# Second feed-forward product computed token-major, with its scale moved to the vector engine and the turn-back transposes removed

A Trainium2 kernel in raw Bass, reviewed for correctness before it was run.

## The reference

~~~python
import numpy as np
import jax
import jax.numpy as jnp
def _softmax(x, axis=-1):
    return jax.nn.softmax(x, axis=axis)
def _gelu(x):
    return jax.nn.gelu(x, approximate=True)
def _silu(x):
    return jax.nn.silu(x)
def _sigmoid(x):
    return jax.nn.sigmoid(x)
def _layernorm(x, axis=-1, eps=1e-05):
    m = jnp.mean(x, axis=axis, keepdims=True)
    v = jnp.var(x, axis=axis, keepdims=True)
    return (x - m) / jnp.sqrt(v + eps)
def _scatter_add(tgt, idx, src, axis=0):
    return tgt.at[idx].add(src)
def _segment_sum(src, seg, n):
    return jax.ops.segment_sum(src, seg, n)
kernel_name = 'mk_seq_preln_d1_jaxref_r4_96f8ed'
def setup_inputs(seed: int=0):
    np.random.seed(seed)
    _w = jnp.asarray
    def _L0_attn_setup():
        import jax, jax.numpy as jnp
        import numpy as np
        B, T, D = (2, 512, 256)
        H = 16
        HD = D // H
        WINDOW = 128
        N_GLOBAL = 1
        SCALE = 1.0 / np.sqrt(HD)
        def _attend_mask(T):
            idx = jnp.arange(T)
            dist = jnp.abs(idx[:, None] - idx[None, :])
            attend = dist <= WINDOW
            glb = idx < N_GLOBAL
            attend = attend | glb[:, None] | glb[None, :]
            return attend
        key = jax.random.key(seed)
        ks = jax.random.split(key, 5)
        scale_w = 1.0 / np.sqrt(D)
        return {'x': jax.random.normal(ks[0], (B, T, D), dtype=jnp.float32), 'Wq': jax.random.normal(ks[1], (D, D), dtype=jnp.float32) * scale_w, 'Wk': jax.random.normal(ks[2], (D, D), dtype=jnp.float32) * scale_w, 'Wv': jax.random.normal(ks[3], (D, D), dtype=jnp.float32) * scale_w, 'Wo': jax.random.normal(ks[4], (D, D), dtype=jnp.float32) * scale_w}
    _L0_attn_in = _L0_attn_setup()
    def _L0_ffn_setup():
        import jax, jax.numpy as jnp
        import numpy as np
        def _bitlinear(x, w_latent):
            scale = jax.lax.stop_gradient(jnp.clip(jnp.mean(jnp.abs(w_latent), axis=1, keepdims=True), 1e-05, None))
            tern = jnp.clip(jnp.round(w_latent / scale), -1.0, 1.0)
            w = w_latent + jax.lax.stop_gradient(tern - w_latent)
            return x @ (w * scale).T
        key = jax.random.key(seed)
        ks = jax.random.split(key, 6)
        dim, hidden, rank = (256, 1024, 16)
        B, S = (4, 1024)
        x = jax.random.normal(ks[0], (B, S, dim), dtype=jnp.float32)
        w_fc = 0.02 * jax.random.normal(ks[1], (hidden, dim), dtype=jnp.float32)
        w_proj = 0.02 * jax.random.normal(ks[2], (dim, hidden), dtype=jnp.float32)
        u = 0.02 * jax.random.normal(ks[3], (hidden, rank), dtype=jnp.float32)
        v = 0.02 * jax.random.normal(ks[4], (rank, dim), dtype=jnp.float32)
        fast_b = jax.random.normal(ks[5], (rank, rank), dtype=jnp.float32)
        gate = jnp.float32(0.05)
        return {'x': x, 'fast_b': fast_b, 'w_fc': w_fc, 'w_proj': w_proj, 'u': u, 'v': v, 'gate': gate}
    _L0_ffn_in = _L0_ffn_setup()
    _d = {'L0_attn_x': _L0_attn_in['x'], 'L0_attn_Wq': _L0_attn_in['Wq'], 'L0_attn_Wk': _L0_attn_in['Wk'], 'L0_attn_Wv': _L0_attn_in['Wv'], 'L0_attn_Wo': _L0_attn_in['Wo'], 'L0_ffn_fast_b': _L0_ffn_in['fast_b'], 'L0_ffn_w_fc': _L0_ffn_in['w_fc'], 'L0_ffn_w_proj': _L0_ffn_in['w_proj'], 'L0_ffn_u': _L0_ffn_in['u'], 'L0_ffn_v': _L0_ffn_in['v'], 'L0_ffn_gate': _L0_ffn_in['gate']}
    _x0 = _d['L0_attn_x']
    _d['L0_attn_x'] = jax.random.normal(jax.random.fold_in(jax.random.key(seed), 1), (4, 2048, 256), dtype=_x0.dtype)
    del _x0
    return _d
def reference(L0_attn_x, L0_attn_Wq, L0_attn_Wk, L0_attn_Wv, L0_attn_Wo, L0_ffn_fast_b, L0_ffn_w_fc, L0_ffn_w_proj, L0_ffn_u, L0_ffn_v, L0_ffn_gate):
    def _L0_attn_ref(x, Wq, Wk, Wv, Wo):
        import jax, jax.numpy as jnp
        import numpy as np
        B, T, D = (2, 512, 256)
        H = 16
        HD = D // H
        WINDOW = 128
        N_GLOBAL = 1
        SCALE = 1.0 / np.sqrt(HD)
        def _attend_mask(T):
            idx = jnp.arange(T)
            dist = jnp.abs(idx[:, None] - idx[None, :])
            attend = dist <= WINDOW
            glb = idx < N_GLOBAL
            attend = attend | glb[:, None] | glb[None, :]
            return attend
        Bb, Tt, Dd = x.shape
        q = (x @ Wq.T).reshape(Bb, Tt, H, HD).transpose(0, 2, 1, 3)
        k = (x @ Wk.T).reshape(Bb, Tt, H, HD).transpose(0, 2, 1, 3)
        v = (x @ Wv.T).reshape(Bb, Tt, H, HD).transpose(0, 2, 1, 3)
        attend = _attend_mask(Tt)
        logits = jnp.einsum('bhqd,bhkd->bhqk', q, k) * SCALE
        logits = jnp.where(attend[None, None, :, :], logits, -jnp.inf)
        weights = jax.nn.softmax(logits, axis=-1)
        weights = jnp.nan_to_num(weights)
        out = jnp.einsum('bhqk,bhkd->bhqd', weights, v)
        out = out.transpose(0, 2, 1, 3).reshape(Bb, Tt, Dd)
        return out @ Wo.T
    def _L0_ffn_ref(x, fast_b, w_fc, w_proj, u, v, gate):
        import jax, jax.numpy as jnp
        import numpy as np
        def _bitlinear(x, w_latent):
            scale = jax.lax.stop_gradient(jnp.clip(jnp.mean(jnp.abs(w_latent), axis=1, keepdims=True), 1e-05, None))
            tern = jnp.clip(jnp.round(w_latent / scale), -1.0, 1.0)
            w = w_latent + jax.lax.stop_gradient(tern - w_latent)
            return x @ (w * scale).T
        h = _bitlinear(x, w_fc) + gate * (x @ v.T @ fast_b.T @ u.T)
        r = jnp.maximum(h, 0.0)
        return _bitlinear(r * r, w_proj)
    x = L0_attn_x
    x = x + _L0_attn_ref(_layernorm(x, axis=-1), L0_attn_Wq, L0_attn_Wk, L0_attn_Wv, L0_attn_Wo)
    x = x + _L0_ffn_ref(_layernorm(x, axis=-1), L0_ffn_fast_b, L0_ffn_w_fc, L0_ffn_w_proj, L0_ffn_u, L0_ffn_v, L0_ffn_gate)
    return x
_drawn_inputs = setup_inputs
def setup_inputs(seed=0):
    import zlib
    import numpy as np
    out = dict(_drawn_inputs(seed))
    spreads = {}
    factors = {'L0_ffn_fast_b': 8.0, 'L0_ffn_u': 8.0, 'L0_ffn_v': 8.0}
    for name, (base, spread) in spreads.items():
        noise = np.random.default_rng([zlib.crc32(name.encode()), seed]).standard_normal(out[name].shape)
        drawn = base * np.exp(spread * noise) if base else spread * noise
        out[name] = jnp.asarray(drawn.astype(out[name].dtype))
    for name, factor in factors.items():
        out[name] = (out[name] * factor).astype(out[name].dtype)
    return out
~~~

## The kernel before

This version passed the check below.

Parts that the change does not touch are left out, as marked.

~~~python
from contextlib import ExitStack
import numpy as np
import concourse.bass as bass
from concourse import mybir
ACT = mybir.ActivationFunctionType
ALU = mybir.AluOpType
AX = mybir.AxisListType
F32 = mybir.dt.float32
F32R = mybir.dt.float32r
BF16 = mybir.dt.bfloat16
P = 128
B, T, D = 4, 2048, 256
H, HD = 16, 16
HID = 1024
RANK = 16
MH = HID // P
N = B * T
KT = D // P
GT = 512
TB = GT // P
G = N // GT
GB = T // GT
VW = HD + 1
VROW = H * VW
EPS = 1e-5
QSCALE = 1.0 / float(np.sqrt(HD))
NEG = -3.0e38
ROUND = 4
DMA = 16
HIGH, MID, LOW = 0, 1, 2
PLACE = ({LOW: 0, MID: 1, HIGH: 2}, {HIGH: 0, MID: 1, LOW: 2})
SLOTS = 6
SINGLES = ((MID, HIGH, HIGH), (HIGH, MID, HIGH))
SLOT_ROWS = SLOTS * HD
SHIFT_ROWS = 3
NQ = 4
UPG = H // NQ
UNITS = G * UPG
UPB = GB * UPG
P0_BUFS = 2 * UPG
WIN = GT + 2 * P
# ... lines 42 to 79 left out
class Norm:
    STEPS = 9
    def __init__(self, nc, ctx, name):
        def sb(n, shape):
            return ctx.enter_context(nc.sbuf_tensor(f"{name}_{n}", shape, F32))
# ... lines 85 to 92 left out
        self.s_step = ctx.enter_context(nc.semaphore(f"{name}_step"))
        self.s_sd = ctx.enter_context(nc.semaphore(f"{name}_sd"))
        self.s_back = ctx.enter_context(nc.semaphore(f"{name}_back"))
# ... lines 96 to 137 left out
def stage_project(nc, x, weights, qk_dram, kf_dram, va_dram):
    with ExitStack() as ctx:
        def sb(name, shape, dt=F32):
            return ctx.enter_context(nc.sbuf_tensor(f"p_{name}", shape, dt))
        def sem(name):
            return ctx.enter_context(nc.semaphore(f"p_{name}"))
# ... lines 144 to 155 left out
        banks = [ctx.enter_context(nc.psum_tensor(f"p_bank{i}", [P, GT], F32)) for i in range(8)]
# ... lines 157 to 166 left out
        STORES = 2 * KT + 2
        x_v = x.rearrange("b (g t p) d -> (b g) p t d", t=TB, p=P)
        LN, LT, LP = 1, 2, 3
# ... lines 170 to 250 left out
        def _(act):
            for w in range(3):
                act.wait_ge(s_wt, w + 1)
                act.activation(wt_hi[:, w].rearrange("p k n -> p (k n)"), banks[w][:], ACT.Copy).then_inc(s_whi, 1)
            def mid(q, u):
                act.wait_ge(s_rest, q.g * 4 + u + 1)
                act.activation(parts[:, q.par, u, PLACE[u // KT][MID], :], rest[:, u, :], ACT.Copy).then_inc(s_mid, 1)
            def body(at):
                q = at(LP)
                if q:
                    wait(act, s_out[q.par], q.half * DMA * STORES)
                for u in range(2 * KT):
                    if q:
# ... lines 264 to 266 left out
                        act.activation(parts[:, q.par, u, PLACE[u // KT][HIGH], :], qk_bank[u][:], ACT.Copy,
                                       scale=QSCALE if u < KT else 1.0).then_inc(s_high, 1)
                    if u == KT and (t := at(LT)):
                        wait(act, s_v, (t.g - 2) * 2 + 2)
                        for k in range(KT):
                            act.wait_ge(s_t, t.g * KT + k + 1)
                            act.activation(xt_hi[:, t.par, k, :], t_bank[k][:], ACT.Copy).then_inc(s_hi, 1)
                    if q and u:
                        mid(q, u - 1)
# ... lines 276 to 290 left out
        def _(dve):
# ... lines 292 to 297 left out
            def body(at):
                q = at(LP)
                for u in range(2 * KT):
                    if q:
                        dve.wait_ge(s_high, q.g * 4 + u + 1)
                        wait(dve, s_low, (q.g - 1) * 4 + u + 1)
                        dve.scalar_tensor_tensor(out=rest[:, u, :], in0=qk_bank[u][:],
                                                 scalar=QSCALE if u < KT else 1.0,
                                                 in1=parts[:, q.par, u, PLACE[u // KT][HIGH], :],
                                                 op0=ALU.mult, op1=ALU.subtract).then_inc(s_rest, 1)
                    if u == KT and (t := at(LT)):
                        for k in range(KT):
                            dve.wait_ge(s_hi, t.g * KT + k + 1)
                            dve.tensor_tensor(xt_lo[:, t.par, k, :], t_bank[k][:],
                                              xt_hi[:, t.par, k, :].bitcast(F32), ALU.subtract).then_inc(s_lo, 1)
                    if u == 1 and (t := at(LN)):
                        dve.wait_ge(s_x[t.ring], (t.turn + 1) * DMA)
                        norm.front(dve, xb[:, t.ring], t)
                if q := at(LN):
# ... lines 317 to 347 left out
SCORE_TILES = ((0, 0, 1, 0, 3), (0, 3, -1, 0, 1),
               (1, 0, 0, 0, 2), (1, 2, 3, 2, 2),
               (2, 0, 4, 3, 1), (2, 1, 2, 1, 3))
HEAD_COLS = 3 * GT
CUT_LOW = ((0, 1), (6, 1), (8, 2))
CUT_HIGH = ((2, 2), (5, 1), (11, 1))
SUM_ORDER = (1, 2, 0, 3, -1, 4)
CHUNK = 2 * GT
CHUNKS = NQ * HEAD_COLS // CHUNK
TILES = NQ * TB
TURN_OF_M, TURN_OF_S, TURN_BANKS = 3, TILES + 1, 3
TURN_OF_TILE = tuple(j if j < TURN_OF_M else j + 1 for j in range(TILES))
TILE_OF_TURN = {k: j for j, k in enumerate(TURN_OF_TILE)}
TURNS = TILES + 2
assert TURNS % TURN_BANKS == 0
L_KEY0, L_MAX, L_SHIFT, L_SCORE, L_SUM, L_OUT, L_STORE = 2, 3, 4, 6, 7, 8, 9
AFTER_TILE = (
# ... lines 365 to 370 left out
def stage_attend(nc, qk_dram, va_dram, o_dram):
    with ExitStack() as ctx:
        def sb(name, shape, dt=F32):
            return ctx.enter_context(nc.sbuf_tensor(f"a_{name}", shape, dt))
        def sem(name):
            return ctx.enter_context(nc.semaphore(f"a_{name}"))
# ... lines 377 to 400 left out
        score = [ctx.enter_context(nc.psum_tensor(f"a_score{i}", [P, CHUNK], F32)) for i in range(2)]
        sum_bank = ctx.enter_context(nc.psum_tensor("a_sum", [P, GT], F32))
        turn = [ctx.enter_context(nc.psum_tensor(f"a_turn{i}", [P, GT], F32)) for i in range(TURN_BANKS)]
# ... lines 404 to 418 left out
        LOADS = 2 * (1 + len(SINGLES[0]))
# ... lines 420 to 465 left out
        def _(pool):
# ... lines 467 to 478 left out
            for g in range(2):
                for q in range(UPG):
                    pool.memset(kw[g][q][SLOT_ROWS:rows, :, :], 1.0).then_inc(s_ones, 1)
                    pool.wait_ge(s_ones, g * UPG + q + 1)
            exp_turn = Turn(pool, s_exp, "exp_turn", CHUNKS // 2, CHUNKS // 2)
# ... lines 484 to 493 left out
            def body(at):
                if u := at(L_SCORE):
                    pool.wait_ge(s_p0, u.n + 1)
                    if u.gi == 0:
                        pool.tensor_tensor(p0[:, u.p0], p0[:, u.p0], gate0[:], ALU.mult).then_inc(s_gate, 1)
                        pool.wait_ge(s_gate, u.batch * UPG + u.hq + 1)
                        pool.wait_ge(s_v0[u.hq], (u.batch + 1) * DMA)
                    wait(pool, s_num, u.n - 3)
                    values = v0[:, u.hq * NQ * VW:(u.hq + 1) * NQ * VW].rearrange("p (h e) -> p h e", h=NQ)
                    pool.tensor_tensor(
                        t0[:, u.hq], values[:, :, 0:HD].unsqueeze(1).broadcast_to([P, TB, NQ, HD]),
                        p0[:, u.p0].rearrange("p h t -> p t h").unsqueeze(3).broadcast_to([P, TB, NQ, HD]),
                        ALU.mult).then_inc(s_t0, 1)
                if u := at(L_SHIFT):
                    pool.wait_ge(s_m_read, u.n + 1)
# ... lines 509 to 521 left out
                if u := at(L_STORE):
# ... lines 523 to 527 left out
                    pool.tensor_tensor(o, num[:, u.upar], rden[:, u.upar].unsqueeze(3).broadcast_to([P, TB, NQ, HD]),
                                       ALU.mult).then_inc(s_o, 1)
            march(pool, body, L_STORE)
        @block.tensor
        def _(pe):
            pe.wait_ge(s_init, 4)
            pe.wait_ge(s_pool, 2)
            def body(at):
# ... lines 536 to 567 left out
                def max_tile(j):
# ... lines 569 to 584 left out
                    pe.matmul(turn[k % TURN_BANKS][:, hi:hi + 1], lhs, k0[0:SLOT_ROWS, key:key + 1],
                              start=True, stop=True).then_inc(s_tile, 1)
                def score_bank(n):
                    if not us:
# ... lines 589 to 640 left out
        def _(act):
            def body(at):
                if u := at(L_STORE):
# ... lines 644 to 646 left out
                    act.activation(turned[:, u.upar],
                                   turn[TURN_OF_S % TURN_BANKS][:].rearrange("p (t h e) -> p t h e", t=TB, h=NQ)
                                   [:, :, :, 0:VW], ACT.Copy).then_inc(s_s_read, 1)
                if u := at(L_OUT):
                    act.wait_ge(s_sum, u.n + 1)
                    wait(act, s_s, u.n - 1)
                    act.activation(sums[:, u.upar, :], sum_bank[:], ACT.Copy).then_inc(s_sumout, 1)
                us, ud = at(L_SCORE), at(L_SHIFT)
                for c in range(CHUNKS):
# ... lines 656 to 666 left out
                    if ud and c == 3:
                        act.wait_ge(s_shift, ud.n * 3 + 1)
                        act.activation(shift[:, ud.upar, MID, :], rest[:], ACT.Copy).then_inc(s_shift, 1)
                    if ud and c == 1:
                        t_in = turn[TURN_OF_M % TURN_BANKS][0:TILES, 0:P]
# ... lines 672 to 674 left out
                        act.activation(shift[:, ud.upar, HIGH, :], t_in, ACT.Copy, scale=-1.0)
                        act.activation(neg[:], t_in, ACT.Copy, scale=-1.0).then_inc(s_m_read, 1)
            march(act, body, L_STORE)
        @block.vector
        def _(dve):
# ... lines 680 to 686 left out
            def body(at):
# ... lines 688 to 707 left out
                if uo:
                    wait(dve, s_o, uo.n - 1)
                    dve.wait_ge(s_s_read, uo.n + 1)
                    dve.tensor_tensor(den[:, uo.upar], turned[:, uo.upar, :, :, HD],
                                      p0[:, uo.p0].rearrange("p h t -> p t h"), ALU.add).then_inc(s_den, 1)
                if ux:
                    dve.wait_ge(s_tile_read, ux.n * TILES + TILES)
# ... lines 715 to 731 left out
class Weights:
    def __init__(self, nc, ctx):
        def sb(name, shape, dt=F32):
            return ctx.enter_context(nc.sbuf_tensor(f"w_{name}", shape, dt))
        self.ident = sb("ident", [P, P])
        self.wo_hi, self.wo_lo = sb("wo_hi", [P, KT, D], F32R), sb("wo_lo", [P, KT, D], F32R)
        self.w1_hi, self.w1_lo = sb("w1_hi", [P, KT, HID], F32R), sb("w1_lo", [P, KT, HID], F32R)
        self.w2_t = sb("w2_t", [P, MH, D], F32R)
        self.mag2 = sb("mag2", [P, KT])
def stage_row_zero(nc, qk_dram, kf_dram, va_dram, o_dram, wo, fast_b, w_fc, w_proj, u, v, gate, weights):
    CH = T // GT
    NB = T // P
    QR = 32
    RUN = 32
    with ExitStack() as ctx:
        def sb(name, shape, dt=F32):
            return ctx.enter_context(nc.sbuf_tensor(f"z_{name}", shape, dt))
        def sem(name):
            return ctx.enter_context(nc.semaphore(f"z_{name}"))
# ... lines 751 to 757 left out
        EARLY = B - 1
# ... lines 759 to 770 left out
        wo_in = sb("wo_in", [P, KT, D])
        w1_in = sb("w1_in", [P, MH, D])
        w1_low = sb("w1_low", [P, MH, D])
        w2_in = sb("w2_in", [P, KT, HID])
        w2_tern = sb("w2_tern", [P, KT, HID])
        mag1, half1, nhalf1 = sb("mag1", [P, MH]), sb("half1", [P, MH]), sb("nhalf1", [P, MH])
        half2, nhalf2 = sb("half2", [P, KT]), sb("nhalf2", [P, KT])
        u_in, u_t = sb("u_in", [P, MH, RANK]), sb("u_t", [P, P])
        u_m = sb("u_m", [P, MH, P])
        tile_of = sb("tile_of", [P, MH])
        fb_t = sb("fb_t", [RANK, RANK])
        fb_rep = sb("fb_rep", [RANK, MH, RANK])
        v_in = sb("v_in", [RANK, D])
        gate_c = sb("gate", [P, 1])
        low_v = sb("low_v", [P, D])
        ident, wo_hi, wo_lo, w1_hi, w1_lo, w2_t, mag2 = (
            weights.ident, weights.wo_hi, weights.wo_lo, weights.w1_hi, weights.w1_lo, weights.w2_t, weights.mag2)
        psum = ctx.enter_context(nc.psum_tensor("z_psum", [P, 8, GT], F32))
        banks = [psum[:, i, :] for i in range(8)]
        scores, turned, sums, total = psum[:, 0:4, :].rearrange("p a n -> p (a n)"), psum[:, 4:6, :], banks[6], banks[7]
        s_q, s_k, s_v, s_pool = sem("q"), sem("k"), [sem("v_first"), sem("v_last")], sem("pool")
        s_qd, s_sc, s_max, s_exp = sem("qd"), sem("sc"), sem("max"), sem("exp")
        s_turn, s_wt, s_sum, s_pick, s_tot, s_row, s_out = (
            sem("turn"), sem("wt"), sem("sum"), sem("pick"), sem("tot"), sem("row"), sem("out"))
        s_in, s_w1in, s_w2in, s_wpool = sem("weights_in"), sem("w1_in"), sem("w2_in"), sem("weights_pool")
        s_prep, s_wolo, s_pt, s_pc = sem("prep"), sem("wo_lo"), sem("prep_turned"), sem("prep_copied")
        s_m1, s_low, s_w1, s_w1hi = sem("low_v"), sem("low"), sem("w1"), sem("w1_hi")
        s_scale, s_tern = sem("scale"), sem("ternary")
        WEIGHTS = 5
        block = ctx.enter_context(nc.Block())
        @block.sync
        def _(sp):
            for dst, src, sem_in in (
                    (w1_in[:], w_fc.rearrange("(m p) k -> p m k", p=P), s_w1in),
# ... lines 805 to 828 left out
        def _(pool):
            identity(pool, ident[:], s_wpool)
            block_mask(pool, tile_of[:], MH, RANK, 0, [s_wpool, 2])
            pool.wait_ge(s_wpool, 5)
            count = [s_pool, 0]
            for k in range(KT):
# ... lines 835 to 842 left out
        POOL_DONE = 3 * (KT + 1) + 5
        @block.vector
        def _(dve):
            def ternary(w, tern, mag, half, nhalf, width, n, steps, terns):
                dve.tensor_reduce(mag[:], w[:], AX.X, ALU.add, apply_absolute_value=True).then_inc(s_scale, 1)
                dve.wait_ge(s_scale, steps + 1)
                dve.tensor_scalar(mag[:], mag[:], 1.0 / width, 1e-5, ALU.mult, ALU.max).then_inc(s_scale, 1)
                dve.wait_ge(s_scale, steps + 2)
                dve.tensor_scalar(half[:], mag[:], 0.5, None, ALU.mult)
                dve.tensor_scalar(nhalf[:], mag[:], -0.5, None, ALU.mult).then_inc(s_scale, 1)
                dve.wait_ge(s_scale, steps + 3)
                for m in range(n):
                    dve.tensor_scalar(tern[:, m, :], w[:, m, :], nhalf[:, m:m + 1], None, ALU.is_lt).then_inc(s_tern, 1)
                dve.wait_ge(s_tern, terns + n)
                for m in range(n):
                    ins = dve.scalar_tensor_tensor(out=tern[:, m, :], in0=w[:, m, :], scalar=half[:, m:m + 1],
                                                   in1=tern[:, m, :], op0=ALU.is_gt, op1=ALU.subtract)
                    ins.then_inc(s_tern, 1)
                dve.wait_ge(s_tern, terns + 2 * n)
            dve.wait_ge(s_w1in, DMA)
            ternary(w1_in, w1_low, mag1, half1, nhalf1, D, MH, 0, 0)
            dve.wait_ge(s_in, WEIGHTS * DMA)
            dve.tensor_copy(fb_rep[:], fb_t[:].unsqueeze(1).broadcast_to([RANK, MH, RANK])).then_inc(s_prep, 1)
            dve.wait_ge(s_m1, 1)
            dve.tensor_scalar(low_v[:], banks[2][:, 0:D], gate_c[:, 0:1], None, ALU.mult).then_inc(s_m1, 1)
            dve.wait_ge(s_pc, 1)
            dve.tensor_tensor(wo_lo[:].rearrange("p k n -> p (k n)"), banks[0][:],
                              wo_hi[:].bitcast(F32).rearrange("p k n -> p (k n)"), ALU.subtract).then_inc(s_wolo, 1)
            for m in range(MH):
                if m % 2 == 0:
                    dve.wait_ge(s_low, m // 2 + 1)
                dve.scalar_tensor_tensor(out=w1_low[:, m, :], in0=w1_low[:, m, :], scalar=mag1[:, m:m + 1],
                                         in1=banks[4 + m // 2][:, m % 2 * D:(m % 2 + 1) * D],
                                         op0=ALU.mult, op1=ALU.add).then_inc(s_w1, 1)
            dve.wait_ge(s_w2in, DMA)
            ternary(w2_in, w2_tern, mag2, half2, nhalf2, HID, KT, 3, 2 * MH)
            for n in range(4):
                k, c = n // 2, n % 2 * GT
                dve.wait_ge(s_w1hi, n + 1)
                dve.tensor_tensor(w1_lo[:, k, c:c + GT], banks[n][:], w1_hi[:, k, c:c + GT].bitcast(F32),
                                  ALU.subtract).then_inc(s_pc, 1)
            dve.memset(qd[:], 0.0).then_inc(s_qd, 1)
            dve.wait_ge(s_q, KT * B * DMA)
            dve.wait_ge(s_pool, POOL_DONE)
            dve.tensor_tensor(q0[:], qp[0], qp[1], ALU.add).then_inc(s_qd, 1)
            dve.wait_ge(s_qd, 2)
            dve.tensor_tensor(q0[:], q0[:], qp[2], ALU.add).then_inc(s_qd, 1)
            dve.wait_ge(s_qd, 3)
            for k in range(KT):
# ... lines 892 to 894 left out
            dve.wait_ge(s_sc, 1)
            dve.tensor_reduce(nmax[:], scores[:], AX.X, ALU.max, negate=True).then_inc(s_max, 1)
            dve.wait_ge(s_exp, 1)
            dve.reciprocal(rden[:], den[:]).then_inc(s_max, 1)
# ... lines 899 to 904 left out
            dve.scalar_tensor_tensor(out=picked[:].rearrange("p h e -> p (h e)"), in0=sums[:, 0:VROW],
                                     scalar=rden[:, 0:1], in1=own[:].rearrange("p h e -> p (h e)"),
                                     op0=ALU.mult, op1=ALU.mult).then_inc(s_pick, 1)
            dve.wait_ge(s_tot, 1)
            dve.tensor_copy(row[:], total[0:B, 0:VROW].rearrange("b (h e) -> b h e", h=H)[:, :, 0:HD]
                            ).then_inc(s_row, 1)
        @block.scalar
        def _(act):
            act.wait_ge(s_pt, 1)
            act.activation(wo_hi[:].rearrange("p k n -> p (k n)"), banks[0][:], ACT.Copy).then_inc(s_pc, 1)
            act.wait_ge(s_pt, 2)
            act.activation(u_t[:], banks[1][:, 0:P], ACT.Copy).then_inc(s_pc, 1)
            act.wait_ge(s_pc, 2)
            for m in range(MH):
                act.activation(u_m[:, m, :], u_t[:], ACT.Copy, scale=tile_of[:, m:m + 1]).then_inc(s_pc, 1)
            for n in range(4):
                act.wait_ge(s_pt, 2 + n + 1)
                k, c = n // 2, n % 2 * GT
                act.activation(w1_hi[:, k, c:c + GT], banks[n][:], ACT.Copy).then_inc(s_w1hi, 1)
            for n in range(4):
                act.wait_ge(s_pt, 6 + n + 1)
                act.activation(w2_t[:, 2 * n:2 * n + 2, :].rearrange("p a b -> p (a b)"), banks[4 + n][:], ACT.Copy
                               ).then_inc(s_pc, 1)
            act.wait_ge(s_max, 1)
            act.activation(w[:], scores[:], ACT.Exp, bias=nmax[:, 0:1], accum_out=den[:, 0:1]).then_inc(s_exp, 1)
        @block.tensor
        def _(pe):
            pe.wait_ge(s_wpool, 5)
            pe.wait_ge(s_in, WEIGHTS * DMA)
            for k in range(KT):
# ... lines 935 to 937 left out
            ins.then_inc(s_pt, 1)
            pe.transpose(banks[1][:, 0:P], u_in[:].rearrange("p m r -> p (m r)"), ident[:]).then_inc(s_pt, 1)
            pe.wait_ge(s_prep, 1)
            pe.matmul(banks[2][:, 0:D], fb_rep[:].rearrange("a m b -> a (m b)"), v_in[:],
                      start=True, stop=True).then_inc(s_m1, 1)
            pe.wait_ge(s_m1, 2)
            pe.wait_ge(s_pc, 2 + MH)
# ... lines 945 to 950 left out
            for n in range(4):
# ... lines 952 to 957 left out
                ins.then_inc(s_pt, 1)
            pe.wait_ge(s_tern, 2 * (MH + KT))
            for n in range(4):
                for i in range(2):
                    for m in range(KT):
                        ins = pe.transpose(banks[4 + n][:, i * D + m * P:i * D + m * P + P],
                                           w2_tern[:, m, (2 * n + i) * P:(2 * n + i + 1) * P], ident[:])
                ins.then_inc(s_pt, 1)
            pe.wait_ge(s_pc, 2 + MH + 4 + 4)
            pe.wait_ge(s_qd, 3 + KT * B)
            pe.wait_ge(s_k, B * DMA)
            for c in range(CH):
                for k in range(KT):
                    for b in range(B):
                        ins = pe.matmul(scores[QR * b:QR * b + QR, c * GT:(c + 1) * GT], qd[:, k, b, :],
                                        kf[:, b, k, c * GT:(c + 1) * GT], start=(k == 0), stop=(k == KT - 1))
# ... lines 974 to 983 left out
                pe.wait_ge(s_v[pair // 2], 2 * DMA)
                for n in range(NB):
                    for b in (pair, pair + 1):
                        ins = pe.matmul(sums[QR * b:QR * b + QR, 0:VROW], wt[:, n, QR * b:QR * b + QR],
                                        va[b][:, n, :], start=(n == 0), stop=(n == NB - 1))
            ins.then_inc(s_sum, 1)
            pe.wait_ge(s_pick, 1)
            pe.matmul(total[0:B, 0:VROW], seq_of[:], picked[:].rearrange("p h e -> p (h e)"),
                      start=True, stop=True).then_inc(s_tot, 1)
def stage_feed(nc, x, o_dram, weights, out):
    with ExitStack() as ctx:
        def sb(name, shape, dt=F32):
            return ctx.enter_context(nc.sbuf_tensor(f"f_{name}", shape, dt))
        def sem(name):
            return ctx.enter_context(nc.semaphore(f"f_{name}"))
        ident, wo_hi, wo_lo, w1_hi, w1_lo, w2_t, mag2 = (
            weights.ident, weights.wo_hi, weights.wo_lo, weights.w1_hi, weights.w1_lo, weights.w2_t, weights.mag2)
        ob = sb("o", [P, 2, TB, D])
        ot_hi, ot_lo = sb("o_t_hi", [P, KT, GT], F32R), sb("o_t_lo", [P, KT, GT], F32R)
        xb = sb("x", [P, 4, TB, D])
        xn = sb("xn", [P, TB, D])
        xt_hi, xt_lo = sb("xt_hi", [P, 2, KT, GT], F32R), sb("xt_lo", [P, 2, KT, GT], F32R)
        r = sb("relu", [P, 4, GT])
        r2 = sb("square", [P, 4, GT])
        r2_hi, r2_lo = sb("square_hi", [P, 4, GT], F32R), sb("square_lo", [P, 4, GT], F32R)
        yt = sb("y_t", [P, KT, GT])
        banks = [ctx.enter_context(nc.psum_tensor(f"f_bank{i}", [P, GT], F32)) for i in range(8)]
        t_bank, a_bank, h_bank, y_bank = banks[0:2], banks[2:4], banks[4:6], banks[6:8]
        norm = Norm(nc, ctx, "n2")
        s_o, s_x = [sem("o_in0"), sem("o_in1")], [sem(f"x_in{i}") for i in range(4)]
        s_ot, s_oth, s_otc, s_a, s_x1 = sem("o_turned"), sem("o_high"), sem("o_low"), sem("attn"), sem("x1")
        s_xt, s_hi, s_lo = sem("xn_turned"), sem("xt_hi"), sem("xt_lo")
        s_h, s_r, s_sq, s_r2hi, s_r2lo = sem("hidden"), sem("relu"), sem("square"), sem("square_hi"), sem("square_lo")
        s_y, s_yc, s_back, s_fin = sem("y"), sem("y_copied"), sem("y_back"), sem("final")
        s_out = [sem(f"out{i}") for i in range(4)]
        x_v = x.rearrange("b (g t p) d -> (b g) p t d", t=TB, p=P)
        out_v = out.rearrange("b (g t p) d -> (b g) p t d", t=TB, p=P)
        block = ctx.enter_context(nc.Block())
        LA, LX, LF, LB = 1, 2, 3, 4
        TURN_O, ACT_O, DVE_O = 3, 3, 2
        @block.sync
        def _(sp):
            def body(at):
                if q := at(LB):
                    sp.wait_ge(s_fin, q.g * KT + KT)
                    sp.dma_start(out_v[bass.ds(q.g, 1)].rearrange("a p t d -> (a p) t d"), xb[:, q.ring]
                                 ).then_inc(s_out[q.ring], DMA)
                if q := at(0):
                    wait(sp, s_ot, (q.g - 2) * KT + KT)
                    sp.dma_start(ob[:, q.par], o_dram[bass.ds(q.g * GT, GT), :]
                                 .rearrange("(t p) d -> p t d", p=P)).then_inc(s_o[q.par], DMA)
                    wait(sp, s_out[q.ring], q.turn * DMA)
                    sp.dma_start(xb[:, q.ring], x_v[bass.ds(q.g, 1)].rearrange("a p t d -> (a p) t d")
                                 ).then_inc(s_x[q.ring], DMA)
            sweep(sp, body, LB)
            for i in range(4):
# ... lines 1040 to 1048 left out
                                           ).then_inc(s_sq, 1)
            sweep(pool, body, LB)
        @block.tensor
        def _(pe):
            def body(at):
                qa, qx, qf, qb = at(LA), at(LX), at(LF), at(LB)
                def back():
                    if not qb:
                        return
                    pe.wait_ge(s_yc, qb.g * KT + KT)
                    for c in range(2):
                        if qf:
                            pe.wait_ge(s_lo, qf.g * KT + c + 1)
                        wait(pe, s_fin, qb.g * KT)
                        for t in range(2):
                            for m in range(KT):
                                ins = pe.transpose(t_bank[c][:, t * D + m * P:t * D + m * P + P],
                                                   yt[:, m, (2 * c + t) * P:(2 * c + t + 1) * P], ident[:])
                        ins.then_inc(s_back, 1)
                def turn_o():
                    if not qa:
                        return
                    pe.wait_ge(s_o[qa.par], (qa.half + 1) * DMA)
                    for k in range(KT):
                        if qb:
                            pe.wait_ge(s_fin, qb.g * KT + k + 1)
                        else:
                            wait(pe, s_lo, (qa.g - 2) * KT + k + 1)
                            wait(pe, s_otc, (qa.g - 1) * KT + k + 1)
                        for t in range(TB):
                            ins = pe.transpose(t_bank[k][:, t * P:t * P + P], ob[:, qa.par, t, k * P:k * P + P],
                                               ident[:])
                        ins.then_inc(s_ot, 1)
                def turn_norm():
                    if not qx:
                        return
                    pe.wait_ge(norm.s_back, norm.done(qx))
                    for k in range(KT):
                        if qa:
                            pe.wait_ge(s_otc, qa.g * KT + k + 1)
                        elif qb:
                            pe.wait_ge(s_fin, qb.g * KT + k + 1)
                        for t in range(TB):
                            ins = pe.transpose(t_bank[k][:, t * P:t * P + P], xn[:, t, k * P:k * P + P], ident[:])
                        ins.then_inc(s_xt, 1)
                def attention_product():
                    if not qa:
                        return
                    pe.wait_ge(s_otc, qa.g * KT + KT)
                    for c in range(2):
                        wait(pe, s_x1, (qa.g - 1) * 2 + c + 1)
                        for t in range(2):
                            cut = slice((2 * c + t) * P, (2 * c + t + 1) * P)
# ... lines 1102 to 1106 left out
                def hidden(j):
                    if not qf:
                        return
                    if j == 0:
                        pe.wait_ge(s_lo, qf.g * KT + KT)
                    wait(pe, s_r, qf.g * MH + j - 1)
                    three_pass(pe, h_bank[j % 2][:], [w1_hi[:, k, j * P:j * P + P] for k in range(KT)],
                               [w1_lo[:, k, j * P:j * P + P] for k in range(KT)],
                               [xt_hi[:, qf.par, k, :] for k in range(KT)],
                               [xt_lo[:, qf.par, k, :] for k in range(KT)]).then_inc(s_h, 1)
                def output(j):
                    if not qf:
                        return
                    pe.wait_ge(s_r2lo, qf.g * MH + j + 1)
                    for m in range(KT):
                        if j == 0:
                            wait(pe, s_yc, (qf.g - 1) * KT + m + 1)
                        wt = w2_t[:, j, m * P:m * P + P]
                        pe.matmul(y_bank[m][:], wt, r2_hi[:, j % 4, :], start=(j == 0), stop=False)
                        ins = pe.matmul(y_bank[m][:], wt, r2_lo[:, j % 4, :], start=False, stop=(j == MH - 1))
                    ins.then_inc(s_y, 1)
                hidden(0)
                hidden(1)
                back()
                for j in range(2, MH):
                    hidden(j)
                    if j == TURN_O:
                        turn_o()
                    output(j - 2)
                turn_norm()
# ... lines 1137 to 1141 left out
        def _(act):
            def squares(q, j):
                wait(act, s_y, q.g * MH + j + 1 - 4)
                act.activation(r[:, j % 4, :], h_bank[j % 2][:], ACT.Relu).then_inc(s_r, 1)
                act.wait_ge(s_r, q.g * MH + j + 1)
                act.activation(r2_hi[:, j % 4, :], r[:, j % 4, :], ACT.Square).then_inc(s_r2hi, 1)
            def body(at):
                qa, qx, qf, qb = at(LA), at(LX), at(LF), at(LB)
                for j in range(MH):
                    if qf:
                        act.wait_ge(s_h, qf.g * MH + j + 1)
                        wait(act, s_sq, qf.g * MH + j + 1 - 4)
                        squares(qf, j)
                    if j == ACT_O and qa:
                        for k in range(KT):
                            act.wait_ge(s_ot, qa.g * KT + k + 1)
                            wait(act, s_a, (qa.g - 1) * 2 + 2)
                            act.activation(ot_hi[:, k, :], t_bank[k][:], ACT.Copy).then_inc(s_oth, 1)
                    if j == 3 and qx:
                        norm.root(act, qx)
                if qx:
                    for k in range(KT):
                        act.wait_ge(s_xt, qx.g * KT + k + 1)
                        wait(act, s_h, (qx.g - 2) * MH + MH)
                        act.activation(xt_hi[:, qx.par, k, :], t_bank[k][:], ACT.Copy).then_inc(s_hi, 1)
                if qf:
                    act.wait_ge(s_y, qf.g * MH + MH)
                    wait(act, s_back, (qf.g - 1) * KT + KT)
                    for m in range(KT):
                        act.activation(yt[:, m, :], y_bank[m][:], ACT.Copy, scale=mag2[:, m:m + 1]).then_inc(s_yc, 1)
            sweep(act, body, LB)
        @block.vector
        def _(dve):
            norm.begin(dve)
            def low_of_squares(q, j):
                dve.wait_ge(s_r2hi, q.g * MH + j + 1)
                dve.wait_ge(s_sq, q.g * MH + j + 1)
                dve.tensor_tensor(r2_lo[:, j % 4, :], r2[:, j % 4, :], r2_hi[:, j % 4, :].bitcast(F32), ALU.subtract
                                  ).then_inc(s_r2lo, 1)
            def body(at):
                qa, qx, qf, qb = at(LA), at(LX), at(LF), at(LB)
                for j in range(MH):
                    if qf:
                        low_of_squares(qf, j)
                    if j == 0 and qb:
                        for c in range(2):
                            dve.wait_ge(s_back, qb.g * KT + c + 1)
                            rows = xb[:, qb.ring, 2 * c:2 * c + 2, :].rearrange("p t d -> p (t d)")
                            dve.tensor_tensor(rows, t_bank[c][:], rows, ALU.add).then_inc(s_fin, 1)
                    if j == DVE_O and qa:
                        for k in range(KT):
                            dve.wait_ge(s_oth, qa.g * KT + k + 1)
                            dve.tensor_tensor(ot_lo[:, k, :], t_bank[k][:], ot_hi[:, k, :].bitcast(F32),
                                              ALU.subtract).then_inc(s_otc, 1)
                    if j == 1 and qx:
                        dve.wait_ge(s_x1, qx.g * 2 + 2)
                        norm.front(dve, xb[:, qx.ring], qx)
                    if j == 3 and qx:
                        wait(dve, s_xt, (qx.g - 1) * KT + KT)
                        norm.back(dve, xb[:, qx.ring], xn[:], qx)
                if qx:
                    for k in range(KT):
                        dve.wait_ge(s_hi, qx.g * KT + k + 1)
                        dve.tensor_tensor(xt_lo[:, qx.par, k, :], t_bank[k][:],
                                          xt_hi[:, qx.par, k, :].bitcast(F32), ALU.subtract).then_inc(s_lo, 1)
                if qa:
                    dve.wait_ge(s_x[qa.ring], (qa.turn + 1) * DMA)
                    for c in range(2):
                        dve.wait_ge(s_a, qa.g * 2 + c + 1)
                        rows = xb[:, qa.ring, 2 * c:2 * c + 2, :].rearrange("p t d -> p (t d)")
                        dve.tensor_tensor(rows, a_bank[c][:], rows, ALU.add).then_inc(s_x1, 1)
            sweep(dve, body, LB)
def layer(nc, x, wq, wk, wv, wo, fast_b, w_fc, w_proj, u, v, gate, out):
    qk_dram = nc.dram_tensor("qk_parts", [2, D, 3, N], BF16, kind="Internal").ap()
    kf_dram = nc.dram_tensor("k_whole", [D, N], F32, kind="Internal").ap()
    va_dram = nc.dram_tensor("v_ones", [N, VROW], F32, kind="Internal").ap()
    o_dram = nc.dram_tensor("attention", [N, D], F32, kind="Internal").ap()
# ... lines 1219 to 1224 left out
_INS = ["x", "Wq", "Wk", "Wv", "Wo", "fast_b", "w_fc", "w_proj", "u", "v", "gate"]
def kernel(**inputs):
# ... lines 1227 to 1230 left out
    for name in _INS:
# ... lines 1232 to 1236 left out
        args.append(nc.dram_tensor(f"in_{name}", a.shape, mybir.dt.from_np(a.dtype), kind="ExternalInput").ap())
    out = nc.dram_tensor("out", (B, T, D), F32, kind="ExternalOutput").ap()
# ... lines 1239 to 1242 left out
~~~

## The change

The second feed-forward product now uses the squared activations as the stationary operand and `w2_t` as the moving one, so its result lands in PSUM with tokens on partitions. That removes the transposes back to token-major and the `yt` copy on the scalar engine. The per-feature ternary scale becomes a broadcast row, `mag_row`, built once by multiplying a matrix of ones with `diag(mag2)`. The vector engine multiplies each bank by that row and adds the residual, and the o-transposes move one step earlier.

~~~diff
--- before.py
+++ after.py
@@ -736,9 +736,9 @@
         self.ident = sb("ident", [P, P])
         self.wo_hi, self.wo_lo = sb("wo_hi", [P, KT, D], F32R), sb("wo_lo", [P, KT, D], F32R)
         self.w1_hi, self.w1_lo = sb("w1_hi", [P, KT, HID], F32R), sb("w1_lo", [P, KT, HID], F32R)
         self.w2_t = sb("w2_t", [P, MH, D], F32R)
-        self.mag2 = sb("mag2", [P, KT])
+        self.mag_row = sb("mag_row", [P, 2 * D])
 def stage_row_zero(nc, qk_dram, kf_dram, va_dram, o_dram, wo, fast_b, w_fc, w_proj, u, v, gate, weights):
     CH = T // GT
     NB = T // P
     QR = 32
@@ -773,19 +773,21 @@
         w1_low = sb("w1_low", [P, MH, D])
         w2_in = sb("w2_in", [P, KT, HID])
         w2_tern = sb("w2_tern", [P, KT, HID])
         mag1, half1, nhalf1 = sb("mag1", [P, MH]), sb("half1", [P, MH]), sb("nhalf1", [P, MH])
-        half2, nhalf2 = sb("half2", [P, KT]), sb("nhalf2", [P, KT])
+        mag2, half2, nhalf2 = sb("mag2", [P, KT]), sb("half2", [P, KT]), sb("nhalf2", [P, KT])
+        mag_diag = sb("mag_diag", [P, KT, P])
+        ones = sb("ones", [P, P])
         u_in, u_t = sb("u_in", [P, MH, RANK]), sb("u_t", [P, P])
-        u_m = sb("u_m", [P, MH, P])
+        u_m = w[:, 0:MH * P].rearrange("p (m q) -> p m q", m=MH)
         tile_of = sb("tile_of", [P, MH])
         fb_t = sb("fb_t", [RANK, RANK])
         fb_rep = sb("fb_rep", [RANK, MH, RANK])
         v_in = sb("v_in", [RANK, D])
         gate_c = sb("gate", [P, 1])
         low_v = sb("low_v", [P, D])
-        ident, wo_hi, wo_lo, w1_hi, w1_lo, w2_t, mag2 = (
-            weights.ident, weights.wo_hi, weights.wo_lo, weights.w1_hi, weights.w1_lo, weights.w2_t, weights.mag2)
+        ident, wo_hi, wo_lo, w1_hi, w1_lo, w2_t, mag_row = (
+            weights.ident, weights.wo_hi, weights.wo_lo, weights.w1_hi, weights.w1_lo, weights.w2_t, weights.mag_row)
         psum = ctx.enter_context(nc.psum_tensor("z_psum", [P, 8, GT], F32))
         banks = [psum[:, i, :] for i in range(8)]
         scores, turned, sums, total = psum[:, 0:4, :].rearrange("p a n -> p (a n)"), psum[:, 4:6, :], banks[6], banks[7]
         s_q, s_k, s_v, s_pool = sem("q"), sem("k"), [sem("v_first"), sem("v_last")], sem("pool")
@@ -794,9 +796,9 @@
             sem("turn"), sem("wt"), sem("sum"), sem("pick"), sem("tot"), sem("row"), sem("out"))
         s_in, s_w1in, s_w2in, s_wpool = sem("weights_in"), sem("w1_in"), sem("w2_in"), sem("weights_pool")
         s_prep, s_wolo, s_pt, s_pc = sem("prep"), sem("wo_lo"), sem("prep_turned"), sem("prep_copied")
         s_m1, s_low, s_w1, s_w1hi = sem("low_v"), sem("low"), sem("w1"), sem("w1_hi")
-        s_scale, s_tern = sem("scale"), sem("ternary")
+        s_scale, s_tern, s_mag = sem("scale"), sem("ternary"), sem("mag_row")
         WEIGHTS = 5
         block = ctx.enter_context(nc.Block())
         @block.sync
         def _(sp):
@@ -858,8 +860,10 @@
                     ins = dve.scalar_tensor_tensor(out=tern[:, m, :], in0=w[:, m, :], scalar=half[:, m:m + 1],
                                                    in1=tern[:, m, :], op0=ALU.is_gt, op1=ALU.subtract)
                     ins.then_inc(s_tern, 1)
                 dve.wait_ge(s_tern, terns + 2 * n)
+            dve.memset(ones[:], 1.0)
+            dve.wait_ge(s_wpool, 2)
             dve.wait_ge(s_w1in, DMA)
             ternary(w1_in, w1_low, mag1, half1, nhalf1, D, MH, 0, 0)
             dve.wait_ge(s_in, WEIGHTS * DMA)
             dve.tensor_copy(fb_rep[:], fb_t[:].unsqueeze(1).broadcast_to([RANK, MH, RANK])).then_inc(s_prep, 1)
@@ -875,8 +879,11 @@
                                          in1=banks[4 + m // 2][:, m % 2 * D:(m % 2 + 1) * D],
                                          op0=ALU.mult, op1=ALU.add).then_inc(s_w1, 1)
             dve.wait_ge(s_w2in, DMA)
             ternary(w2_in, w2_tern, mag2, half2, nhalf2, HID, KT, 3, 2 * MH)
+            for m in range(KT):
+                ins = dve.tensor_scalar(mag_diag[:, m, :], ident[:], mag2[:, m:m + 1], None, ALU.mult)
+            ins.then_inc(s_mag, 1)
             for n in range(4):
                 k, c = n // 2, n % 2 * GT
                 dve.wait_ge(s_w1hi, n + 1)
                 dve.tensor_tensor(w1_lo[:, k, c:c + GT], banks[n][:], w1_hi[:, k, c:c + GT].bitcast(F32),
@@ -924,8 +931,10 @@
             for n in range(4):
                 act.wait_ge(s_pt, 6 + n + 1)
                 act.activation(w2_t[:, 2 * n:2 * n + 2, :].rearrange("p a b -> p (a b)"), banks[4 + n][:], ACT.Copy
                                ).then_inc(s_pc, 1)
+            act.wait_ge(s_mag, 2)
+            act.activation(mag_row[:], banks[7][:], ACT.Copy).then_inc(s_mag, 1)
             act.wait_ge(s_max, 1)
             act.activation(w[:], scores[:], ACT.Exp, bias=nmax[:, 0:1], accum_out=den[:, 0:1]).then_inc(s_exp, 1)
         @block.tensor
         def _(pe):
@@ -963,8 +972,14 @@
                         ins = pe.transpose(banks[4 + n][:, i * D + m * P:i * D + m * P + P],
                                            w2_tern[:, m, (2 * n + i) * P:(2 * n + i + 1) * P], ident[:])
                 ins.then_inc(s_pt, 1)
             pe.wait_ge(s_pc, 2 + MH + 4 + 4)
+            pe.wait_ge(s_mag, 1)
+            for c in range(2):
+                for m in range(KT):
+                    ins = pe.matmul(banks[7][:, c * D + m * P:c * D + m * P + P], ones[:], mag_diag[:, m, :],
+                                    start=True, stop=True)
+            ins.then_inc(s_mag, 1)
             pe.wait_ge(s_qd, 3 + KT * B)
             pe.wait_ge(s_k, B * DMA)
             for c in range(CH):
                 for k in range(KT):
@@ -986,8 +1001,9 @@
                     for b in (pair, pair + 1):
                         ins = pe.matmul(sums[QR * b:QR * b + QR, 0:VROW], wt[:, n, QR * b:QR * b + QR],
                                         va[b][:, n, :], start=(n == 0), stop=(n == NB - 1))
             ins.then_inc(s_sum, 1)
+            pe.wait_ge(s_mag, 3)
             pe.wait_ge(s_pick, 1)
             pe.matmul(total[0:B, 0:VROW], seq_of[:], picked[:].rearrange("p h e -> p (h e)"),
                       start=True, stop=True).then_inc(s_tot, 1)
 def stage_feed(nc, x, o_dram, weights, out):
@@ -995,33 +1011,33 @@
         def sb(name, shape, dt=F32):
             return ctx.enter_context(nc.sbuf_tensor(f"f_{name}", shape, dt))
         def sem(name):
             return ctx.enter_context(nc.semaphore(f"f_{name}"))
-        ident, wo_hi, wo_lo, w1_hi, w1_lo, w2_t, mag2 = (
-            weights.ident, weights.wo_hi, weights.wo_lo, weights.w1_hi, weights.w1_lo, weights.w2_t, weights.mag2)
+        ident, wo_hi, wo_lo, w1_hi, w1_lo, w2_t, mag_row = (
+            weights.ident, weights.wo_hi, weights.wo_lo, weights.w1_hi, weights.w1_lo, weights.w2_t, weights.mag_row)
         ob = sb("o", [P, 2, TB, D])
         ot_hi, ot_lo = sb("o_t_hi", [P, KT, GT], F32R), sb("o_t_lo", [P, KT, GT], F32R)
         xb = sb("x", [P, 4, TB, D])
         xn = sb("xn", [P, TB, D])
         xt_hi, xt_lo = sb("xt_hi", [P, 2, KT, GT], F32R), sb("xt_lo", [P, 2, KT, GT], F32R)
         r = sb("relu", [P, 4, GT])
         r2 = sb("square", [P, 4, GT])
         r2_hi, r2_lo = sb("square_hi", [P, 4, GT], F32R), sb("square_lo", [P, 4, GT], F32R)
-        yt = sb("y_t", [P, KT, GT])
+        scaled = sb("scaled", [P, 2, 2 * D])
         banks = [ctx.enter_context(nc.psum_tensor(f"f_bank{i}", [P, GT], F32)) for i in range(8)]
         t_bank, a_bank, h_bank, y_bank = banks[0:2], banks[2:4], banks[4:6], banks[6:8]
         norm = Norm(nc, ctx, "n2")
         s_o, s_x = [sem("o_in0"), sem("o_in1")], [sem(f"x_in{i}") for i in range(4)]
         s_ot, s_oth, s_otc, s_a, s_x1 = sem("o_turned"), sem("o_high"), sem("o_low"), sem("attn"), sem("x1")
         s_xt, s_hi, s_lo = sem("xn_turned"), sem("xt_hi"), sem("xt_lo")
         s_h, s_r, s_sq, s_r2hi, s_r2lo = sem("hidden"), sem("relu"), sem("square"), sem("square_hi"), sem("square_lo")
-        s_y, s_yc, s_back, s_fin = sem("y"), sem("y_copied"), sem("y_back"), sem("final")
+        s_y, s_yc, s_fin = sem("y"), sem("y_scaled"), sem("final")
         s_out = [sem(f"out{i}") for i in range(4)]
         x_v = x.rearrange("b (g t p) d -> (b g) p t d", t=TB, p=P)
         out_v = out.rearrange("b (g t p) d -> (b g) p t d", t=TB, p=P)
         block = ctx.enter_context(nc.Block())
         LA, LX, LF, LB = 1, 2, 3, 4
-        TURN_O, ACT_O, DVE_O = 3, 3, 2
+        TURN_O, ACT_O, DVE_O = 2, 2, 2
         @block.sync
         def _(sp):
             def body(at):
                 if q := at(LB):
@@ -1051,31 +1067,16 @@
         @block.tensor
         def _(pe):
             def body(at):
                 qa, qx, qf, qb = at(LA), at(LX), at(LF), at(LB)
-                def back():
-                    if not qb:
-                        return
-                    pe.wait_ge(s_yc, qb.g * KT + KT)
-                    for c in range(2):
-                        if qf:
-                            pe.wait_ge(s_lo, qf.g * KT + c + 1)
-                        wait(pe, s_fin, qb.g * KT)
-                        for t in range(2):
-                            for m in range(KT):
-                                ins = pe.transpose(t_bank[c][:, t * D + m * P:t * D + m * P + P],
-                                                   yt[:, m, (2 * c + t) * P:(2 * c + t + 1) * P], ident[:])
-                        ins.then_inc(s_back, 1)
                 def turn_o():
                     if not qa:
                         return
                     pe.wait_ge(s_o[qa.par], (qa.half + 1) * DMA)
                     for k in range(KT):
-                        if qb:
-                            pe.wait_ge(s_fin, qb.g * KT + k + 1)
-                        else:
-                            wait(pe, s_lo, (qa.g - 2) * KT + k + 1)
+                        if isinstance(qa.g, int) and qa.g < 2:
                             wait(pe, s_otc, (qa.g - 1) * KT + k + 1)
+                        wait(pe, s_lo, (qa.g - 2) * KT + k + 1)
                         for t in range(TB):
                             ins = pe.transpose(t_bank[k][:, t * P:t * P + P], ob[:, qa.par, t, k * P:k * P + P],
                                                ident[:])
                         ins.then_inc(s_ot, 1)
@@ -1085,10 +1086,10 @@
                     pe.wait_ge(norm.s_back, norm.done(qx))
                     for k in range(KT):
                         if qa:
                             pe.wait_ge(s_otc, qa.g * KT + k + 1)
-                        elif qb:
-                            pe.wait_ge(s_fin, qb.g * KT + k + 1)
+                        else:
+                            wait(pe, s_lo, (qx.g - 1) * KT + k + 1)
                         for t in range(TB):
                             ins = pe.transpose(t_bank[k][:, t * P:t * P + P], xn[:, t, k * P:k * P + P], ident[:])
                         ins.then_inc(s_xt, 1)
                 def attention_product():
@@ -1117,18 +1118,20 @@
                 def output(j):
                     if not qf:
                         return
                     pe.wait_ge(s_r2lo, qf.g * MH + j + 1)
-                    for m in range(KT):
+                    for c in range(2):
                         if j == 0:
-                            wait(pe, s_yc, (qf.g - 1) * KT + m + 1)
-                        wt = w2_t[:, j, m * P:m * P + P]
-                        pe.matmul(y_bank[m][:], wt, r2_hi[:, j % 4, :], start=(j == 0), stop=False)
-                        ins = pe.matmul(y_bank[m][:], wt, r2_lo[:, j % 4, :], start=False, stop=(j == MH - 1))
+                            wait(pe, s_yc, (qf.g - 1) * 2 + c + 1)
+                        for t in range(2):
+                            cut, y = slice((2 * c + t) * P, (2 * c + t + 1) * P), y_bank[c][:, t * D:t * D + D]
+                            pe.matmul(y, r2_hi[:, j % 4, cut], w2_t[:, j, :], start=(j == 0), stop=False,
+                                      skip_group_check=True)
+                            ins = pe.matmul(y, r2_lo[:, j % 4, cut], w2_t[:, j, :], start=False, stop=(j == MH - 1),
+                                            skip_group_check=True)
                     ins.then_inc(s_y, 1)
                 hidden(0)
                 hidden(1)
-                back()
                 for j in range(2, MH):
                     hidden(j)
                     if j == TURN_O:
                         turn_o()
@@ -1163,13 +1166,8 @@
                     for k in range(KT):
                         act.wait_ge(s_xt, qx.g * KT + k + 1)
                         wait(act, s_h, (qx.g - 2) * MH + MH)
                         act.activation(xt_hi[:, qx.par, k, :], t_bank[k][:], ACT.Copy).then_inc(s_hi, 1)
-                if qf:
-                    act.wait_ge(s_y, qf.g * MH + MH)
-                    wait(act, s_back, (qf.g - 1) * KT + KT)
-                    for m in range(KT):
-                        act.activation(yt[:, m, :], y_bank[m][:], ACT.Copy, scale=mag2[:, m:m + 1]).then_inc(s_yc, 1)
             sweep(act, body, LB)
         @block.vector
         def _(dve):
             norm.begin(dve)
@@ -1179,16 +1177,19 @@
                 dve.tensor_tensor(r2_lo[:, j % 4, :], r2[:, j % 4, :], r2_hi[:, j % 4, :].bitcast(F32), ALU.subtract
                                   ).then_inc(s_r2lo, 1)
             def body(at):
                 qa, qx, qf, qb = at(LA), at(LX), at(LF), at(LB)
+                if qb:
+                    dve.wait_ge(s_y, qb.g * MH + MH)
+                    for c in range(2):
+                        dve.tensor_tensor(scaled[:, c], y_bank[c][:], mag_row[:], ALU.mult).then_inc(s_yc, 1)
+                    for c in range(2):
+                        dve.wait_ge(s_yc, qb.g * 2 + c + 1)
+                        rows = xb[:, qb.ring, 2 * c:2 * c + 2, :].rearrange("p t d -> p (t d)")
+                        dve.tensor_tensor(rows, scaled[:, c], rows, ALU.add).then_inc(s_fin, 1)
                 for j in range(MH):
                     if qf:
                         low_of_squares(qf, j)
-                    if j == 0 and qb:
-                        for c in range(2):
-                            dve.wait_ge(s_back, qb.g * KT + c + 1)
-                            rows = xb[:, qb.ring, 2 * c:2 * c + 2, :].rearrange("p t d -> p (t d)")
-                            dve.tensor_tensor(rows, t_bank[c][:], rows, ALU.add).then_inc(s_fin, 1)
                     if j == DVE_O and qa:
                         for k in range(KT):
                             dve.wait_ge(s_oth, qa.g * KT + k + 1)
                             dve.tensor_tensor(ot_lo[:, k, :], t_bank[k][:], ot_hi[:, k, :].bitcast(F32),
~~~

## The check

The check is the build for the chip, then a run in the instruction-level simulator with its race detector on. The run must end, and the outputs must be finite and agree with the reference within bounds. The ways it can end:

A. it passes
B. a data race: two accesses to the same memory (SBUF, PSUM or DRAM) that nothing orders, a PSUM bank conflict among them
C. a semaphore race: a wait that different increments can meet, or an increment or clear that is not ordered with a wait and can change what the wait sees
D. deadlock or hang: instructions wait on each other for ever, whether the build finds the cycle, the simulator stops, or the run times out
E. NaN or inf turns up in an output or on the way
F. wrong values: finite, but they differ from the reference by more than the check allows
G. a read of memory that was never written or still holds another tile's data, or an access out of bounds
H. the build refuses the kernel: no space, an operand or instruction that the hardware rules do not allow, or a check of the builder such as low-precision accumulation
I. the chip stops the program with an error

## The review, before the run

**Accumulation groups in `y_bank` (least trusted).** Each `y_bank[c]` is one 2 KiB bank and now holds two accumulation groups, `y_bank[c][:, t * D:t * D + D]` for t = 0 and 1. Both cover all 128 partitions, and both stay open from j = 0 to j = 7. Both first matmuls use `start=(j == 0)`.

The Trainium skill's page "PSUM — Partial Sum Buffer" says a starting matmul clears the written-bits of the whole bank on every quadrant it writes, not just those of its own columns. One bank, step by step:
- j=0, t=0: hi starts, clears the bank and writes columns 0–255. lo adds.
- j=0, t=1: hi starts and clears the bank again, including the bits of columns 0–255. It then writes columns 256–511, and lo adds.
- j=1, t=0: hi has `start=False`, but the bits of columns 0–255 are clear, so it overwrites. The j=0 partial sum is lost.
- From there on, both halves add normally.

Token tiles 0 and 2 of every group of four therefore miss hidden units 0–127, one eighth of the sum. Tiles 1 and 3 are right.

`skip_group_check=True` silences a check on groups but does not change what the bits do. Starting only at `j == 0 and t == 0` would have been sound. The older interleaved groups, `sums[QR * b:QR * b + QR, ...]` and `scores`, sit in different quadrants, so they do not show that this form is safe.

Size of the error: with the enlarged `u`, `v` and `fast_b`, h has a spread near 2.6. The feed-forward output then has a spread near 3.5, and a missing eighth is an error near 1.2 on half the rows. No tolerance hides that. The values stay finite.

**`y_bank` reuse.** DVE waits `s_y, qb.g * MH + MH`, and `s_y` rises once per j, eight per group. PE waits `s_yc, (qf.g - 1) * 2 + c + 1` before its first write to bank c. DVE raises `s_yc` twice per group at the head of the same trip. Safe.

**`scaled`.** The read-after-write is covered by `dve.wait_ge(s_yc, qb.g * 2 + c + 1)`. Reuse in the next trip is ordered through `s_r2lo`, PE and `s_y`.

**`t_bank`.** At trip i, a=i-1, x=i-2 and f=i-3.
- `turn_o` waits `s_lo, (qa.g - 2) * KT + k + 1`, which is the last reader from trip i-1.
- At a=1 no norm has yet used the banks, and the `s_otc` wait covers that.
- `turn_norm` waits on `s_otc`. In the tail (x=15, no a) it waits `s_lo` for x=14. Safe.

**Deadlock.** PE runs `hidden(2)`, then `turn_o`, then `output(0)`. ACT at j=2 needs `hidden(2)` and then `s_ot`. DVE at j=2 needs `s_r2hi` of j=2, which ACT raises before `ot_hi`. The head of DVE's trip needs only outputs from PE's previous trip. No cycle found.

**`s_fin`.** Two increments per group match SP's `q.g * KT + KT`.

**`s_mag`.** DVE makes it 1, PE waits 1 and makes it 2, ACT waits 2 and makes it 3, and PE waits 3 before `total`. The increments are strictly chained.

**`banks[7]`.** `s_pc` reaches 2+8+4+4=18 before the scale matmuls, so the `w2_t` copies are finished. The wait on 3 protects the copy from `total`.

**`ones`, `mag_diag`, `ident`.** DVE's in-order increment covers `ones` and both diagonals. `s_wpool >= 2` matches the count at which `block_mask` takes over from `identity`.

**`u_m` inside `w`.** PE's reads precede `s_low`. `Exp` overwrites `w` only after `s_max`, which follows `s_sc` from PE. Ordered.

**Layout.** `mag_row[:, c*D + m*P + q]` is `mag2[q, m]`, which matches the columns of `w2_t`. The token cut `(2c+t)*P` matches `xb[:, ring, 2c+t]`.

**Space.** The row-zero stage drops 4 KiB of `u_m` and gains about 3.5 KiB. In the feed stage `scaled` is the size of `yt`, and `mag_row` adds 2 KiB to a stage of roughly 120 KiB. Each output is 256 columns inside one bank.

Chances: A 8%, B 3%, C 1%, D 3%, E 1%, F 79%, G 1%, H 3%, I 1%.

Forecast: F

## The result

The version gave wrong values.

~~~text
output 0 (4, 2048, 256): relative error 2.155e-01 (under 2e-2 is asked for); farthest at (1, 895, 239): -17.251846313476562 for 0.35296130180358887
~~~

## The repair

A later version passed the same check. Against the failing version:

~~~diff
--- before.py
+++ after.py
@@ -1118,19 +1118,19 @@
                 def output(j):
                     if not qf:
                         return
                     pe.wait_ge(s_r2lo, qf.g * MH + j + 1)
                     for c in range(2):
                         if j == 0:
                             wait(pe, s_yc, (qf.g - 1) * 2 + c + 1)
                         for t in range(2):
                             cut, y = slice((2 * c + t) * P, (2 * c + t + 1) * P), y_bank[c][:, t * D:t * D + D]
-                            pe.matmul(y, r2_hi[:, j % 4, cut], w2_t[:, j, :], start=(j == 0), stop=False,
+                            pe.matmul(y, r2_hi[:, j % 4, cut], w2_t[:, j, :], start=(j == 0 and t == 0), stop=False,
                                       skip_group_check=True)
                             ins = pe.matmul(y, r2_lo[:, j % 4, cut], w2_t[:, j, :], start=False, stop=(j == MH - 1),
                                             skip_group_check=True)
                     ins.then_inc(s_y, 1)
                 hidden(0)
                 hidden(1)
                 for j in range(2, MH):
                     hidden(j)
                     if j == TURN_O:
~~~

## Why

The fault is in the first matmul of `output(j)`: `pe.matmul(y, r2_hi[:, j % 4, cut], w2_t[:, j, :], start=(j == 0), ...)`, inside `for t in range(2)`. The target is `y_bank[c][:, t * D:t * D + D]`. Each bank is `[P, GT]` in fp32, 512 columns or 2 KiB, so t = 0 and t = 1 are two halves of one bank. Both sums stay open from j = 0 to j = 7, and both begin with `start` true.

The Trainium skill's page "PSUM — Partial Sum Buffer" says that a starting matmul clears the written-bits, not the data, over the whole bank on the quadrants it writes. Here that is all four quadrants. For one bank:

- j = 0, t = 0: the high pass clears the bits and writes columns 0–255. The low pass adds.
- j = 0, t = 1: the high pass clears the bits of the whole bank, those of columns 0–255 included, and writes columns 256–511. The low pass adds.
- j = 1, t = 0: the high pass has `start` false, but the bits of columns 0–255 are clear. It overwrites, and the sum for j = 0 is gone.
- j = 1, t = 1: the bits are set, so it adds. Every later matmul adds in both halves.

Token tiles 0 and 2 of each group of four thus lose hidden units 0–127. Tiles 1 and 3 are whole.

The message fits. Token 895 is 1·512 + 2·128 + 127, which is tile 2 of its group: c = 1, t = 0, a damaged half. The two values there differ by 17.6.

The overall figure is of the right size too, if the relative error is a ratio of norms; its formula is not shown. If the eight parts carry equal variance, an eighth missing on half the rows removes 1/16 of the feed-forward variance. That gives 0.25 times the feed-forward share of the output's norm, and 0.2155 asks for a share near 0.86, which no output shown measures.

The version before gave each `y_bank[m]` a single group over all 512 columns, so its one start per bank cleared nothing that was still needed.

The repair changes one expression, to `start=(j == 0 and t == 0)`. The t = 0 start now clears the whole bank once. The first matmul of t = 1 finds its bits clear and overwrites whatever the last group left there. No later start falls in that bank until the next group, so at j = 1 both halves add. This cures the sum and does not merely quiet a check.

`skip_group_check=True` stands in both versions, so it does not account for the difference between them. The bank order, the `s_yc` and `s_y` waits, `scaled`, `mag_row` and the moved `TURN_O` and `ACT_O` are also unchanged in the version that passed. The four `start=True` scale matmuls into `banks[7]` share a bank as well, but each is a complete group and nothing is added afterwards.

What the evidence leaves open: no per-tile error table is shown, so the damage to exactly tiles 0 and 2 rests on the arithmetic and one located point. What `skip_group_check` suppresses, and whether the build would have refused the failing version without it, is not run.

## On a chip

Yes: the skill's PSUM page reports, as measured on trn2, that a second starting matmul in the same bank and quadrants makes the first group's next matmul overwrite its partial sum, with no error raised. The chip would return the same kind of finite, wrong numbers; no run on a chip is shown.

## The review in hindsight

The review named the fault and the letter. The step that decided it was counting the open groups per bank from the slice `y_bank[c][:, t * D:t * D + D]`, then following the written-bits through j = 0 and j = 1 instead of treating disjoint columns as independent. It also named the sound form, `j == 0 and t == 0`, which is the repair, and the tiles it marked as damaged include the one that holds the farthest point.

Its error figure, "near 1.2 on half the rows", is a typical spread and not a bound; the farthest point is off by 17.6. Its statement that `skip_group_check=True` silences a check on groups has nothing printed behind it but the name; no run shows what it suppresses.

## What to carry to other kernels

When a change swaps the operands of a matmul or splits a PSUM bank into column ranges, count how many accumulation groups are open at once in each bank and quadrant, and list every matmul with `start` true there. Disjoint columns do not protect a group: a start clears the written-bits of the whole bank on the quadrants it writes. For interleaved groups on disjoint columns of one bank, start only on the first matmul issued in each bank and quadrant, and let the other groups' first matmuls overwrite on cleared bits. Check that this start covers every quadrant the other groups write; disjoint partitions within one quadrant are not enough. Several starts in one bank clear no bits that are still needed when each group has had its last matmul before the next one starts; reads of the bank must still be ordered against the later writes.
